# A change to a kernel

A Trainium2 kernel in raw Bass. Each change is traced through the code before it is run; then its result is given, and at the end why.

## The inputs

From the reference program:

~~~python
kernel_name = 'mk_flamingo_gated_d4_seqx_r8_9e8736'
~~~

The reference program's inputs, by name, type and shape:

~~~text
x: float32 [16, 64, 128]
ctx_1024: float32 [16, 64, 128]
itok_BxS_8_8191: int32 [16, 64]
itok_BxS2_1_8191: int32 [16, 64]
mask_BxSxS2_if1: int32 [16, 64, 64]
mask_BxS2_bk0: bool [16, 64]
g_xattn: float32 [4]
g_ffn: float32 [4]
L0_xattn_W: float32 [128, 256]
L0_xattn_b: float32 [128]
L0_ffn_Wq: float32 [128, 256]
L0_ffn_bq: float32 [256]
L0_ffn_bn_gamma: float32 [32]
L0_ffn_bn_beta: float32 [32]
L0_ffn_sub_key0: float32 [32, 16]
L0_ffn_sub_key1: float32 [32, 16]
L0_ffn_expert_down: float32 [128, 128]
L0_ffn_expert_up: float32 [128, 128]
L1_xattn_W_q: float32 [128, 128]
L1_xattn_W_k: float32 [128, 128]
L1_xattn_W_v: float32 [128, 128]
L1_xattn_W_o: float32 [128, 128]
L1_ffn_rW1: float32 [64, 128]
L1_ffn_rb1: float32 [64]
L1_ffn_ln_g: float32 [64]
L1_ffn_ln_b: float32 [64]
L1_ffn_rW2: float32 [8, 64]
L1_ffn_rb2: float32 [8]
L1_ffn_qW: float32 [8, 128, 128]
L1_ffn_qb: float32 [8, 128]
L1_ffn_kW: float32 [8, 128, 128]
L1_ffn_kb: float32 [8, 128]
L1_ffn_vW: float32 [8, 128, 128]
L1_ffn_vb: float32 [8, 128]
L1_ffn_oW: float32 [8, 128, 128]
L1_ffn_ob: float32 [8, 128]
L2_xattn_Wq: float32 [128, 128]
L2_xattn_Wk: float32 [128, 128]
L2_xattn_Wv: float32 [128, 128]
L2_xattn_Wo: float32 [128, 128]
L2_ffn_gate_w: float32 [16, 128]
L2_ffn_w1: float32 [16, 64, 128]
L2_ffn_w3: float32 [16, 64, 128]
L2_ffn_w2: float32 [16, 128, 64]
L2_ffn_sw1: float32 [64, 128]
L2_ffn_sw3: float32 [64, 128]
L2_ffn_sw2: float32 [128, 64]
L3_xattn_ln_x_g: float32 [128]
L3_xattn_ln_x_b: float32 [128]
L3_xattn_ln_l_g: float32 [128]
L3_xattn_ln_l_b: float32 [128]
L3_xattn_q_gamma: float32 [64]
L3_xattn_k_gamma: float32 [64]
L3_xattn_W_q: float32 [128, 128]
L3_xattn_W_kv: float32 [128, 256]
L3_xattn_W_out: float32 [128, 128]
L3_xattn_b_out: float32 [128]
L3_ffn_fast_b: float32 [16, 16]
L3_ffn_w_fc: float32 [512, 128]
L3_ffn_w_proj: float32 [128, 512]
L3_ffn_u: float32 [512, 16]
L3_ffn_v: float32 [16, 128]
L3_ffn_gate: float32 []
~~~

## The kernel

This version passes the check below. Parts that the changes do not touch are left out, as marked.

~~~python
from contextlib import ExitStack
import numpy as np
import concourse.bass as bass
from concourse import mybir
F32 = mybir.dt.float32
I32 = mybir.dt.int32
ACT = mybir.ActivationFunctionType
ALU = mybir.AluOpType
AX = mybir.AxisListType
P = 128
BATCH, SEQ, DIM = 16, 64, 128
TOKENS = BATCH * SEQ
TILES = TOKENS // P
HEADS, HEAD_DIM = 16, 8
HALF = 512
PK_HEADS, PK_KEYS, PK_TOP = 8, 32, 4
PK_EXPERTS = 128
PK_GROUPS = 2 * PK_HEADS
PK_FAR = PK_EXPERTS // PK_KEYS
AE, AE_HID = 8, 64
FE, FE_HID, FE_TOP = 16, 64, 4
PAIRS = FE // 2 + 1
L_HEADS, L_DIM = 2, 64
KEYS = 2 * SEQ
HIDDEN, RANK = 512, 16
CHUNKS = HIDDEN // P
EPS = 1e-5
MASKED = -1e30
SCALE8 = float(HEAD_DIM ** -0.5)
V_COLS = 32
RING_K, RING_Q, RING_V = 4, 8, 5
PAIRS_H = HEADS // 2
POOL_HEADS = 12
PACK = [
    ("ident", P), ("w1t", P), ("w2t", P), ("ones", P),
    ("rows", 5 * P),
    ("pk_wq", 2 * P), ("pk_bq", 2), ("pk_gamma", 1), ("pk_beta", 1), ("pk_keys", 2 * P),
    ("pk_group", 8), ("pk_mean", P), ("pk_down", P), ("pk_up", P),
    ("a1_q", P), ("a1_k", P), ("a1_v", P), ("a1_o", P), ("head_rows", HEADS),
# ... lines 40 to 53 left out
PACK_COLS = _at
GROUPS = ["rows", "pk_up", "head_rows", "e_ob", "e_o", "sink", "f_w2", "b_gate"]
def group_ends():
    return [OFFSET[name][0] + OFFSET[name][1] for name in GROUPS]
def build(nc, d_x, d_ctx, d_ctxt, d_pack, d_gates, d_qpos, d_kpos, d_mask, d_keep, d_out, layers=8):
    ctx = ExitStack()
    with ctx:
        def sb(name, cols, dt=F32):
            return ctx.enter_context(nc.sbuf_tensor(name, [P, cols], dt))
        def sem(name):
            return ctx.enter_context(nc.semaphore(name))
        bank = [ctx.enter_context(nc.psum_tensor(f"bank{i}", [P, HALF], F32)) for i in range(8)]
        pack = sb("pack", PACK_COLS)
        def W(name, a=0, n=None, rows=P):
            at, width = OFFSET[name]
            return pack[0:rows, at + a:at + a + (width if n is None else n)]
        X = sb("X", TOKENS)
        H = sb("H", TOKENS)
        HT = sb("HT", TOKENS)
        CT = sb("ctxT", TOKENS)
        KBD = sb("KBD", RING_K * 2 * HEADS * SEQ)
        SCR = sb("scratch", 16384)
        VM = sb("VM", RING_V * 2 * PAIRS_H * V_COLS)
        QT = sb("QT", RING_Q * P)
        KT = sb("KT", RING_Q * P)
        PB = sb("probs", 2 * HEADS * SEQ)
        PTB = sb("probsT", 2 * HEADS * SEQ)
        OTB = sb("heads_outT", 2 * P)
# ... lines 82 to 86 left out
        rstd = sb("rstd", TILES)
        neghalf = sb("neghalf", 2 * P)
        rowmax = sb("rowmax", HEADS)
        rsum = sb("rsum", 2 * HEADS)
# ... lines 91 to 95 left out
        ND = QT[:, 0:TILES * SEQ]
        MADD = QT[:, TILES * SEQ:2 * TILES * SEQ]
        small = sb("small", 512)
        GATES = sb("expert_gates", TILES * AE)
        GT = H[0:AE, :]
        OB = sb("out_bias", P)
# ... lines 102 to 106 left out
        MV = mv[:, :].rearrange("p (t c) -> p t c", c=2)
        STATS = stats[:, :].rearrange("p (t c) -> p t c", c=6)
# ... lines 109 to 127 left out
        class Order:
            def __init__(self, eng, name):
                self.eng, self.sem, self.n = eng, own[name], 0
            def mark(self, ins):
                ins.then_inc(self.sem, 1)
                self.n += 1
            def settle(self):
                self.eng.wait_ge(self.sem, self.n)
            def link(self, ins):
                self.mark(ins)
                self.settle()
        def end_layer(eng, k):
            eng.drain().then_inc(layer_end, 1)
            eng.wait_ge(layer_end, 5 * (k + 1))
        first_use = {0: (0,), 1: (1,), 2: (2,), 3: (3, 4), 4: (5,), 5: (6,), 6: (7,)}
        def norm_vector(v, order, src, dst, n):
            for t in range(TILES):
                order.mark(v.bn_stats(STATS[:, t, :], src(t)))
            order.settle()
            for t in range(TILES):
                last = v.bn_aggr(MV[:, t, :], STATS[:, t, :])
            last.then_inc(var_ready, 1)
            v.wait_ge(rstd_ready, n + 1)
            for t in range(TILES):
                v.tensor_scalar(dst(t), src(t), MV[:, t, 0:1], rstd[:, t:t + 1], ALU.subtract, ALU.mult)\
                    .then_inc(normed, 1)
        def norm_pool(g, order, n):
            g.wait_ge(var_ready, n + 1)
            order.link(g.tensor_scalar(var_eps[:, :], MV[:, :, 1], EPS, None, ALU.add))
            g.tensor_tensor(rstd[:, :], var_eps[:, :], neghalf[:, 0:TILES], ALU.pow).then_inc(rstd_ready, 1)
        def turn_tensor(pe, src, norm_n, banks=(0, 1)):
            for t in range(TILES):
                pe.wait_ge(normed, TILES * norm_n + t + 1)
                ins = pe.transpose(bank[banks[t // 4]][:, P * (t % 4):P * (t % 4) + P], src(t), ident)
                if t % 4 == 3:
                    ins.then_inc(turned, 1)
        def turn_scalar(a, n, banks=(0, 1)):
            for j in range(2):
                a.wait_ge(turned, 2 * n + j + 1)
                a.copy(HT[:, HALF * j:HALF * j + HALF], bank[banks[j]][:, :]).then_inc(ht_ready, 1)
        def x_tile(t):
            return Xt[:, t, :]
        def h_tile(t):
            return Ht[:, t, :]
        def ht(t, n=1):
            return HT[:, P * t:P * (t + n)]
        def add_to_x(v, k, half, src):
            xs = X[:, HALF * half:HALF * half + HALF]
            return v.scalar_tensor_tensor(xs, src, gate[:, k:k + 1], xs, ALU.mult, ALU.add)
        CS = small[:, 0:BATCH]
        CSB = SCR[:, 0:TOKENS]
        def l0x_vector(v, o):
            v.wait_ge(in_ctx, 16)
            o.link(v.tensor_reduce(CS, CT[:, :].rearrange("p (b s) -> p b s", b=BATCH), AX.X, ALU.add))
            v.tensor_scalar(CSB.rearrange("p (b s) -> p b s", b=BATCH),
                            CS[:, :, None].to_broadcast([P, BATCH, SEQ]), 1.0 / SEQ, None, ALU.mult)\
                .then_inc(ctx_mean, 1)
            v.wait_ge(in_x, 16)
            norm_vector(v, o, x_tile, h_tile, 0)
            v.wait_ge(gate_ready, 1)
            for j in range(2):
                v.wait_ge(l0_out, j + 1)
                add_to_x(v, 0, j, bank[2 + j][:, :])
        def l0x_tensor(pe):
            pe.wait_ge(in_pack[0], 16)
            turn_tensor(pe, h_tile, 0)
            pe.wait_ge(ctx_mean, 1)
            for t in range(TILES):
                pe.wait_ge(ht_ready, t // 4 + 1)
                out = bank[2 + t // 4][:, P * (t % 4):P * (t % 4) + P]
                pe.matmul(out, ht(t), W("w1t"), start=True, stop=False)
                pe.matmul(out, CSB[:, P * t:P * t + P], W("w2t"), start=False, stop=False)
                ins = pe.matmul(out, W("ones", rows=1), W("rows", row_at["b0"], P, rows=1), start=False, stop=True)
                if t % 4 == 3:
                    ins.then_inc(l0_out, 1)
        qa = SCR[:, 0:2048].rearrange("p (a t) -> p a t", a=2)
        qn = SCR[:, 2048:4096].rearrange("p (a t) -> p a t", a=2)
        sq = SCR[:, 4096:6144].rearrange("p (a t) -> p a t", a=2)
        sc = SCR[:, 6144:10240].rearrange("p (t g k) -> p t g k", t=TILES, g=PK_GROUPS)
        mk = SCR[:, 10240:14336].rearrange("p (t g k) -> p t g k", t=TILES, g=PK_GROUPS)
        pw = SCR[:, 14336:16384].rearrange("p (b h i k) -> p b h i k", b=2, h=PK_HEADS, i=PK_FAR)
        gelu_t = SCR[:, 0:1024]
        wg = SCR[:, 2048:3072]
        wexp = SCR[:, 3072:4096].rearrange("p (t e) -> p t e", t=TILES)
        keybd = SCR[:, 14336:14592]
        keysq = SCR[:, 14592:14848]
        pkst = small[:, 0:64]
        n2 = small[:, 64:192]
        rn = small[:, 192:320]
        top8 = small[:, 320:448]
        totals = small[:, 448:464]
        rtot = small[:, 464:480]
        rem = small[:, 480:488]
        near = small[:, 488:496]
        farw = small[:, 496:497]
        p0n = PTB[:, 0:TILES * PK_HEADS * PK_FAR]
        p0nt = p0n[:, :].rearrange("p (t h i) -> p t h i", t=TILES, h=PK_HEADS)
        knorm = PTB[:, 512:512 + 2 * P]
        pk_q, pk_qa = sem("pk_q"), sem("pk_qa")
        pk_keysq, pk_keysum, pk_keyn2, pk_keyr = sem("pk_keysq"), sem("pk_keysum"), sem("pk_keyn2"), sem("pk_keyr")
        pk_keyready = sem("pk_keyready")
        pk_rowstat, pk_stat, pk_qvar, pk_qrstd = sem("pk_rowstat"), sem("pk_stat"), sem("pk_qvar"), sem("pk_qrstd")
        pk_qn, pk_sq, pk_score, pk_norm2 = sem("pk_qn"), sem("pk_sq"), sem("pk_score"), sem("pk_norm2")
        pk_n2, pk_rn, pk_sc, pk_exp = sem("pk_n2"), sem("pk_rn"), sem("pk_sc"), sem("pk_exp")
        pk_p0, pk_pw, pk_w, pk_wt, pk_wg = sem("pk_p0"), sem("pk_pw"), sem("pk_w"), sem("pk_wt"), sem("pk_wg")
        pk_eh, pk_gelu, pk_out, pk_pwread = sem("pk_eh"), sem("pk_gelu"), sem("pk_out"), sem("pk_pwread")
        pk_scread = sem("pk_scread")
        def l0f_keys_vector(v, o):
            v.tensor_tensor(keysq, W("pk_keys"), W("pk_keys"), ALU.mult).then_inc(pk_keysq, 1)
            v.wait_ge(pk_keysum, 1)
            v.tensor_scalar(knorm[:, :], bank[2][:, 0:2 * P], 1e-24, None, ALU.max).then_inc(pk_keyn2, 1)
            v.wait_ge(pk_keyr, 1)
            v.tensor_tensor(keybd, W("pk_keys"), knorm[:, :], ALU.mult).then_inc(pk_keyready, 1)
        def l0f_vector(v, o):
            norm_vector(v, o, x_tile, h_tile, 1)
            l0f_keys_vector(v, o)
            st = pkst[:, 0:24].rearrange("p (a c) -> p a c", a=4)
            agg = pkst[:, 24:28].rearrange("p (a c) -> p a c", a=2)
            for a_ in range(2):
                for j in range(2):
                    v.wait_ge(pk_qa, 2 * a_ + j + 1)
                    o.mark(v.bn_stats(st[:, 2 * a_ + j, :], qa[:, a_, HALF * j:HALF * j + HALF]))
            o.settle()
            for a_ in range(2):
                o.mark(v.bn_aggr(agg[:, a_, :], st[:, 2 * a_:2 * a_ + 2, :].rearrange("p a c -> p (a c)")))
            o.settle()
            msq = pkst[:, 28:30]
            o.link(v.tensor_tensor(msq, agg[:, :, 0], agg[:, :, 0], ALU.mult))
            v.tensor_tensor(agg[:, :, 1], agg[:, :, 1], msq, ALU.add).then_inc(pk_rowstat, 1)
            v.wait_ge(pk_stat, 1)
            stat = pkst[:, 30:32]
            o.link(v.tensor_copy(stat, bank[2][:, 0:2]))
            mean2, qvar = pkst[:, 32:33], pkst[:, 33:34]
            o.link(v.tensor_tensor(mean2, stat[:, 0:1], stat[:, 0:1], ALU.mult))
            o.link(v.tensor_tensor(qvar, stat[:, 1:2], mean2, ALU.subtract))
            v.tensor_scalar(pkst[:, 34:35], qvar, EPS, None, ALU.add).then_inc(pk_qvar, 1)
            v.wait_ge(pk_qrstd, 1)
            scale, shift = pkst[:, 36:37], pkst[:, 37:38]
            o.link(v.tensor_tensor(scale, pkst[:, 35:36], W("pk_gamma"), ALU.mult))
            o.link(v.tensor_tensor(pkst[:, 38:39], stat[:, 0:1], scale, ALU.mult))
            o.link(v.tensor_tensor(shift, W("pk_beta"), pkst[:, 38:39], ALU.subtract))
            for a_ in range(2):
                v.tensor_scalar(qn[:, a_, :], qa[:, a_, :], scale, shift, ALU.mult, ALU.add).then_inc(pk_qn, 1)
            v.wait_ge(pk_norm2, 1)
            v.tensor_scalar(n2, bank[3][:, 0:P], 1e-24, None, ALU.max).then_inc(pk_n2, 1)
            v.wait_ge(pk_rn, 1)
            rng = rn.rearrange("p (t g) -> p t g", t=TILES)
            for t in range(TILES):
                v.wait_ge(pk_score, t + 1)
                v.tensor_tensor(sc[:, t], bank[4 + t % 4][:, :].rearrange("p (g k) -> p g k", g=PK_GROUPS),
                                rng[:, t, :, None].to_broadcast([P, PK_GROUPS, PK_KEYS]), ALU.mult)\
                    .then_inc(pk_sc, 1)
                v.wait_ge(pk_sc, 2 * t + 1)
                for g_ in range(PK_GROUPS):
                    o.mark(v.max(top8[:, 8 * g_:8 * g_ + 8], sc[:, t, g_, :]))
                o.settle()
                fourth = top8.rearrange("p (g k) -> p g k", g=PK_GROUPS)[:, :, PK_TOP - 1:PK_TOP]
                v.tensor_tensor(mk[:, t], sc[:, t], fourth.to_broadcast([P, PK_GROUPS, PK_KEYS]), ALU.is_ge)\
                    .then_inc(pk_sc, 1)
            hh = "p (h c) k -> p h c k"
            for t in range(TILES):
                v.wait_ge(pk_exp, t + 1)
                o.link(v.tensor_tensor(mk[:, t], mk[:, t], sc[:, t], ALU.mult))
                first = mk[:, t].rearrange(hh, c=2)[:, :, 0, :]
                o.mark(v.tensor_reduce(totals, mk[:, t], AX.X, ALU.add))
                o.mark(v.tensor_reduce(rem, first[:, :, PK_FAR:PK_KEYS], AX.X, ALU.add))
                o.settle()
                o.link(v.reciprocal(rtot, totals))
                rt = rtot.rearrange("p (h c) -> p h c", c=2)
                o.mark(v.tensor_tensor(near, rt[:, :, 0], rt[:, :, 1], ALU.mult))
                o.mark(v.tensor_tensor(rem, rem, rt[:, :, 0], ALU.mult))
                o.settle()
                v.tensor_tensor(p0nt[:, t], first[:, :, 0:PK_FAR],
                                near[:, :, None].to_broadcast([P, PK_HEADS, PK_FAR]), ALU.mult).then_inc(pk_p0, 1)
                o.link(v.tensor_reduce(farw, rem, AX.X, ALU.add))
                v.wait_ge(pk_pw, t + 1)
                v.tensor_reduce(wexp[:, t, :], pw[:, t % 2].rearrange("p h i k -> p (i k) h"), AX.X, ALU.add)\
                    .then_inc(pk_pwread, 1)
                v.wait_ge(pk_pwread, t + 1)
                last = wexp[:, t, PK_EXPERTS - 1:PK_EXPERTS]
                v.tensor_tensor(last, last, farw, ALU.add).then_inc(pk_w, 1)
            for j in range(2):
                v.wait_ge(pk_wt, j + 1)
                v.wait_ge(pk_gelu, j + 1)
                v.tensor_tensor(wg[:, HALF * j:HALF * j + HALF], bank[j][:, :],
                                gelu_t[:, HALF * j:HALF * j + HALF], ALU.mult).then_inc(pk_wg, 1)
            for j in range(2):
                v.wait_ge(pk_out, j + 1)
                add_to_x(v, 1, j, bank[4 + j][:, :])
        def l0f_tensor(pe):
            pe.wait_ge(pk_keysq, 1)
            pe.matmul(bank[2][:, 0:2 * P], W("ones"), keysq, start=True, stop=True).then_inc(pk_keysum, 1)
            for j in range(2):
                for a_ in range(2):
                    pass
            for a_ in range(2):
                for j in range(2):
                    pe.wait_ge(ht_ready, 2 * 1 + j + 1)
                    pe.matmul(bank[4 + 2 * a_ + j][:, :], W("pk_wq", P * a_, P), HT[:, HALF * j:HALF * j + HALF],
                              start=True, stop=True).then_inc(pk_q, 1)
            pe.wait_ge(pk_keyn2, 1)
            pe.wait_ge(pk_rowstat, 1)
            agg = pkst[:, 24:28].rearrange("p (a c) -> p a c", a=2)
            for a_ in range(2):
                ins = pe.matmul(bank[2][:, 0:2], W("pk_mean"), agg[:, a_, :], start=(a_ == 0), stop=(a_ == 1))
            ins.then_inc(pk_stat, 1)
            for a_ in range(2):
                pe.wait_ge(pk_sq, a_ + 1)
            for t in range(TILES):
                for a_ in range(2):
                    ins = pe.matmul(bank[3][:, 16 * t + 8 * a_:16 * t + 8 * a_ + 8], sq[:, a_, P * t:P * t + P],
                                    W("pk_group"), start=True, stop=True)
            ins.then_inc(pk_norm2, 1)
            pe.wait_ge(pk_qa, 4)
            pe.wait_ge(pk_keyready, 1)
            for t in range(TILES):
                if t >= 4:
                    pe.wait_ge(pk_sc, 2 * (t - 4) + 1)
                for a_ in range(2):
                    ins = pe.matmul(bank[4 + t % 4][:, 2 * P * a_:2 * P * a_ + 2 * P], qn[:, a_, P * t:P * t + P],
                                    keybd, start=True, stop=True)
                ins.then_inc(pk_score, 1)
            pe.wait_ge(pk_stat, 1)
            for j in range(2):
                if j == 0:
                    pe.wait_ge(pk_qvar, 1)
                if j == 1:
                    pe.wait_ge(pk_n2, 1)
                pe.matmul(bank[2 + j][:, :], W("pk_down"), HT[:, HALF * j:HALF * j + HALF],
                          start=True, stop=True).then_inc(pk_eh, 1)
            for t in range(TILES):
                pe.wait_ge(pk_w, t + 1)
                ins = pe.transpose(bank[t // 4][:, P * (t % 4):P * (t % 4) + P], wexp[:, t, :], ident)
                if t % 4 == 3:
                    ins.then_inc(pk_wt, 1)
            pe.wait_ge(pk_sc, 2 * TILES)
            for t in range(TILES):
                pe.wait_ge(pk_wg, t // 4 + 1)
                ins = pe.matmul(bank[4 + t // 4][:, P * (t % 4):P * (t % 4) + P], wg[:, P * t:P * t + P], W("pk_up"),
                                start=True, stop=True)
                if t % 4 == 3:
                    ins.then_inc(pk_out, 1)
        def l0f_scalar(a):
            for a_ in range(2):
                for j in range(2):
                    a.wait_ge(pk_q, 2 * a_ + j + 1)
                    a.activation(qa[:, a_, HALF * j:HALF * j + HALF], bank[4 + 2 * a_ + j][:, :], ACT.Identity,
                                 bias=W("pk_bq", a_, 1)).then_inc(pk_qa, 1)
            for a_ in range(2):
                a.wait_ge(pk_qn, a_ + 1)
                a.activation(sq[:, a_, :], qn[:, a_, :], ACT.Square).then_inc(pk_sq, 1)
            position_bias_scalar(a)
            for t in range(TILES):
                a.wait_ge(pk_sc, 2 * t + 2)
                a.activation(sc[:, t], sc[:, t], ACT.Exp).then_inc(pk_exp, 1)
            for j in range(2):
                a.wait_ge(pk_eh, j + 1)
                a.activation(gelu_t[:, HALF * j:HALF * j + HALF], bank[2 + j][:, :], ACT.Gelu).then_inc(pk_gelu, 1)
        def l0f_pool(g, o):
            norm_pool(g, o, 1)
            g.wait_ge(pk_keyn2, 1)
            g.tensor_tensor(knorm[:, :], knorm[:, :], neghalf[:, :], ALU.pow).then_inc(pk_keyr, 1)
            g.wait_ge(pk_qvar, 1)
            g.tensor_tensor(pkst[:, 35:36], pkst[:, 34:35], neghalf[:, 0:1], ALU.pow).then_inc(pk_qrstd, 1)
            g.wait_ge(pk_n2, 1)
            g.tensor_tensor(rn, n2, neghalf[:, 0:P], ALU.pow).then_inc(pk_rn, 1)
            position_bias_pool(g)
            for t in range(TILES):
                g.wait_ge(pk_p0, t + 1)
                if t == 0:
                    g.wait_ge(pk_score, TILES)
                if t >= 2:
                    g.wait_ge(pk_pwread, t - 1)
                second = mk[:, t].rearrange("p (h c) k -> p h c k", c=2)[:, :, 1, :]
                shape = [P, PK_HEADS, PK_FAR, PK_KEYS]
                g.tensor_tensor(pw[:, t % 2], p0nt[:, t][:, :, :, None].to_broadcast(shape),
                                second[:, :, None, :].to_broadcast(shape), ALU.mult).then_inc(pk_pw, 1)
        a_proj, a_q, a_k, a_v = sem("a_proj"), sem("a_q"), sem("a_k"), sem("a_v")
        a_kbd = [sem("a_kbd_pool"), sem("a_kbd_scalar")]
        a_s, a_sub, a_exp = sem("a_s"), sem("a_sub"), sem("a_exp")
        a_t, a_r = sem("a_t"), sem("a_r")
        a_norm = [sem("a_norm_pool"), sem("a_norm_vector")]
        a_sum, a_inv, a_max = sem("a_sum"), sem("a_inv"), sem("a_max")
        a_pt = [sem("a_pt0"), sem("a_pt1")]
        a_pv, a_ots, a_out, a_x = sem("a_pv"), sem("a_ots"), sem("a_out"), sem("a_x")
        a_biased, a_sloped = sem("a_biased"), sem("a_sloped")
        rope_q, rope_k = sem("rope_q"), sem("rope_k")
        lead_s, lead_n, lead_t, lead_pv, lead_out = 2, 3, 4, 5, 6
        class Attention:
            def __init__(self, first, experts, tiles_before, gate_k, wq, wk, wv, wo, self_kv, rope=False, biased=False,
                         keys=None):
                self.first, self.experts, self.n = first, experts, experts * TILES
                self.tiles_before, self.gate_k = tiles_before, gate_k
                self.wq, self.wk, self.wv, self.wo = wq, wk, wv, wo
                self.self_kv, self.rope, self.biased, self.keys = self_kv, rope, biased, keys
        spread_keys = SCR[:, 0:8192].rearrange("p (u b h k) -> p u b h k", u=RING_K, b=2, h=HEADS)
        cross1 = Attention(0, 1, 0, 2, "a1_q", "a1_k", "a1_v", "a1_o", False, biased=True, keys=spread_keys)
        moe = Attention(8, AE, 8, 3, "e_q", "e_k", "e_v", "e_o", True, keys=KBDu)
        cross2 = Attention(8 + 8 * AE, 1, 16, 4, None, None, "a2_v", "a2_o", False, rope=True, keys=KBDu)
        bias1 = KBD[:, :].rearrange("p (t h k) -> p t h k", t=TILES, h=HEADS)
        S_BANK, PT_BANK, O_BANK, PJ_BANK, Y_BANK = (0, 1), (2, 3), 4, (5, 6), 7
        PROJECTED = cross1.n + moe.n
        qb_scaled = sb("qb_scaled", AE)
        def attend_tensor(pe, A):
            for s in range(A.n + lead_out + 1):
                i = s - lead_t
                if 0 <= i < A.n:
                    g = A.first + i
                    for half in range(2):
                        pe.wait_ge(a_norm[half], g + 1)
# ... lines 438 to 444 left out
                if 0 <= i < A.n:
                    g = A.first + i
                    if A.rope:
                        pe.wait_ge(rope_q, 2)
# ... lines 449 to 463 left out
                if 0 <= i < A.n:
                    g = A.first + i
                    pe.wait_ge(a_v, g + 1)
                    for half in range(2):
# ... lines 468 to 470 left out
                    for b in range(2):
                        for j in (0, 2, 4, 6, 1, 3, 5, 7):
                            at = 1024 * (g % 2) + P * j + SEQ * b
                            ins = pe.matmul(bank[O_BANK][V_COLS * (j // 2):V_COLS * (j // 2 + 1), SEQ * b:SEQ * b + SEQ],
                                            VMu[:, g % RING_V, b, j, :], PTB[:, at:at + SEQ],
                                            start=(j % 2 == 0), stop=(j % 2 == 1))
                    ins.then_inc(a_pv, 1)
                i = s
                if i < A.n:
                    g, t, e = A.first + i, i // A.experts, i % A.experts
                    if g > 1:
                        pe.wait_ge(a_v, g - 1)
# ... lines 483 to 495 left out
                if 0 <= i < A.n:
                    g, t, e = A.first + i, i // A.experts, i % A.experts
                    pe.wait_ge(a_ots, g + 1)
                    y = bank[Y_BANK][:, 0:P]
# ... lines 500 to 507 left out
        def attend_scalar(a, A):
            for s in range(A.n + lead_pv + 1):
                i = s - 1
                if 0 <= i < A.n:
                    g, e = A.first + i, i % A.experts
                    a.wait_ge(a_proj, g + 1)
                    pj, q0 = bank[PJ_BANK[g % 2]], P * (g % RING_Q)
# ... lines 515 to 546 left out
                if 0 <= i < A.n:
                    g = A.first + i
                    for half in range(2):
                        a.wait_ge(a_t, 2 * g + half + 1)
                        if g >= 2:
                            a.wait_ge(a_pv, g - 1)
                        at = 1024 * (g % 2) + HALF * half
                        a.copy(PTB[:, at:at + HALF], bank[PT_BANK[half]][:, :]).then_inc(a_pt[half], 1)
                i = s - lead_pv
                if 0 <= i < A.n:
                    g = A.first + i
                    a.wait_ge(a_pv, g + 1)
                    if g >= 2:
# ... lines 560 to 562 left out
                if 0 <= i < A.n:
                    g = A.first + i
                    for half in range(2):
                        a.wait_ge(a_sub, 2 * g + half + 1)
                        at = 1024 * (g % 2) + HALF * half
                        a.activation(PB[:, at:at + HALF], PB[:, at:at + HALF], ACT.Exp).then_inc(a_exp, 1)
        def attend_vector(v, o, A):
            for s in range(lead_s, A.n + lead_out + 2):
                i = s - lead_n
                if 0 <= i < A.n:
                    g, t, e = A.first + i, i // A.experts, i % A.experts
                    probs = PB[:, 1024 * (g % 2):1024 * (g % 2) + 1024].rearrange("p (h k) -> p h k", h=HEADS)
                    r = rsum[:, 8 * (g % 2):8 * (g % 2) + 8]
                    sums = (rsum[:, 16:24], rsum[:, 24:32])
                    gated = GATES[:, AE * t + e:AE * t + e + 1] if A.experts > 1 else W("ones", 0, 1)
                    for half in range(2):
                        v.wait_ge(a_exp, 2 * g + half + 1)
                        v.tensor_reduce(sums[half], probs[:, 8 * half:8 * half + 8], AX.X, ALU.add)\
                            .then_inc(a_sum, 1)
                    for half in range(2):
                        v.wait_ge(a_sum, 2 * g + half + 1)
                        if A.biased:
                            o.link(v.tensor_scalar(sums[half], sums[half], 1.0, None, ALU.add))
                        v.reciprocal(sums[half], sums[half]).then_inc(a_inv, 1)
                    v.wait_ge(a_inv, 2 * g + 1)
                    v.tensor_scalar(r, sums[0], gated, None, ALU.mult).then_inc(a_r, 1)
                    v.wait_ge(a_inv, 2 * g + 2)
                    v.scalar_tensor_tensor(probs[:, 8:16], probs[:, 8:16], gated,
                                           sums[1][:, :, None].to_broadcast([P, 8, SEQ]), ALU.mult, ALU.mult)\
                        .then_inc(a_norm[1], 1)
                i = s - lead_s
                if 0 <= i < A.n:
                    g = A.first + i
                    parts = []
                    for half in range(2):
# ... lines 598 to 601 left out
                    for half, (probs, scores, m) in enumerate(parts):
                        v.wait_ge(a_s, 2 * g + half + 1)
                        if A.biased:
                            if g >= 2 and half == 0:
                                v.wait_ge(a_t, 2 * (g - 1))
                            v.tensor_tensor(probs, scores, bias1[:, i, 8 * half:8 * half + 8, :], ALU.add)\
                                .then_inc(a_biased, 1)
                            v.wait_ge(a_biased, 2 * i + half + 1)
                            scores = probs
                        v.tensor_reduce(m, scores, AX.X, ALU.max).then_inc(a_max, 1)
                    if g >= 2 and not A.biased:
                        v.wait_ge(a_t, 2 * (g - 1))
                    for half, (probs, scores, m) in enumerate(parts):
                        v.wait_ge(a_max, 2 * g + half + 1)
                        v.tensor_tensor(probs, probs if A.biased else scores, m[:, :, None].to_broadcast([P, 8, SEQ]),
                                        ALU.subtract).then_inc(a_sub, 1)
                i = s - lead_out - 1
                if 0 <= i < A.n and i % A.experts == A.experts - 1:
                    g, t = A.first + i, i // A.experts
                    v.wait_ge(a_out, g + 1)
                    v.scalar_tensor_tensor(Xt[:, t, :], bank[Y_BANK][:, 0:P], gate[:, A.gate_k:A.gate_k + 1],
                                           Xt[:, t, :], ALU.mult, ALU.add).then_inc(a_x, 1)
        def attend_pool(gp, A):
            for s in range(A.n + lead_n):
                i = s - 1
                if 0 <= i < A.n:
                    g = A.first + i
                    if A.rope:
                        gp.wait_ge(rope_k, 2)
# ... lines 631 to 634 left out
                    keys = KT[:, P * (g % RING_Q):P * (g % RING_Q) + P].rearrange("p (b k) -> p b k", b=2)
                    shape = [P, 2, POOL_HEADS, SEQ]
                    gp.tensor_tensor(A.keys[:, g % RING_K, :, 0:POOL_HEADS, :], keys[:, :, None, :].to_broadcast(shape),
                                     W("head_rows", 0, POOL_HEADS)[:, None, :, None].to_broadcast(shape), ALU.mult)\
                        .then_inc(a_kbd[0], 1)
                i = s - lead_n
                if 0 <= i < A.n:
                    g = A.first + i
                    gp.wait_ge(a_r, g + 1)
                    at = 1024 * (g % 2)
                    probs = PB[:, at:at + HALF].rearrange("p (h k) -> p h k", h=8)
                    r = rsum[:, 8 * (g % 2):8 * (g % 2) + 8]
                    gp.tensor_tensor(probs, probs, r[:, :, None].to_broadcast([P, 8, SEQ]), ALU.mult)\
                        .then_inc(a_norm[0], 1)
        def l1x_vector(v, o):
            norm_vector(v, o, x_tile, h_tile, 2)
            attend_vector(v, o, cross1)
        def l1x_pool(g, o):
            norm_pool(g, o, 2)
            attend_pool(g, cross1)
        bias_heads = bias1.rearrange("p t h k -> p h t k")
        def position_bias_scalar(a):
            for h in range(HEADS):
                ins = a.mul(bias_heads[:, h], ND.rearrange("p (t k) -> p t k", t=TILES),
                            float(np.float32((2.0 ** (-8.0 / HEADS)) ** (h + 1))))
            ins.then_inc(a_sloped, 1)
        def position_bias_pool(g):
            g.wait_ge(a_sloped, 1)
            for t in range(TILES):
                g.tensor_tensor(bias1[:, t], bias1[:, t],
                                MADD[:, SEQ * t:SEQ * t + SEQ][:, None, :].to_broadcast([P, HEADS, SEQ]), ALU.add)
        r_h, r_turned, r_relu, r_logits, r_sub, r_exp = (sem("r_h"), sem("r_turned"), sem("r_relu"), sem("r_logits"),
                                                         sem("r_sub"), sem("r_exp"))
# ... lines 668 to 674 left out
        def pick(v, o, logits, n, top, sub_sem, exp_sem, out, buf):
# ... lines 676 to 678 left out
            for t in range(TILES):
                o.mark(v.max(m8t[:, t, :], lt[:, t, :]))
            o.settle()
            o.mark(v.tensor_tensor(mt, lt, m8t[:, :, top - 1:top].to_broadcast([P, TILES, n]), ALU.is_ge))
            v.tensor_tensor(et, lt, m8t[:, :, 0:1].to_broadcast([P, TILES, n]), ALU.subtract).then_inc(sub_sem, 1)
            v.wait_ge(exp_sem, 1)
            o.settle()
# ... lines 686 to 689 left out
        def l1f_vector(v, o):
            norm_vector(v, o, x_tile, h_tile, 3)
            v.tensor_scalar(qb_scaled[:, :], W("e_qb"), SCALE8, None, ALU.mult).then_inc(r_ob, 1)
            v.wait_ge(r_h, 1)
            norm_vector(v, o, lambda t: bank[2][:, AE_HID * t:AE_HID * (t + 1)],
                        lambda t: r1[:, AE_HID * t:AE_HID * (t + 1)], 4)
            v.wait_ge(r_logits, 1)
            gt = GATES[:, :].rearrange("p (t e) -> p t e", t=TILES)
            pick(v, o, bank[3][:, 0:TILES * AE].rearrange("p (t e) -> p t e", t=TILES), AE, 2, r_sub, r_exp, gt,
                 (lg, lge, msk, m8)).then_inc(r_gates, 1)
            v.wait_ge(r_gates, 1)
            attend_vector(v, o, moe)
# ... lines 702 to 764 left out
        def l2x_vector(v, o):
            norm_vector(v, o, x_tile, h_tile, 5)
            for r in range(4):
# ... lines 768 to 773 left out
                def by_batch(x):
                    return x.rearrange("p (b s) -> p b s", b=8)
# ... lines 776 to 778 left out
                v.tensor_tensor(by_batch(t_sin[:, at:at + HALF]), by_batch(bank[3 + 2 * (r % 2)][:, :]),
                                W(f"sin{src}")[:, None, :].to_broadcast(shape), ALU.mult).then_inc(rp_b, 1)
            attend_vector(v, o, cross2)
        def l2x_pool(g, o):
            norm_pool(g, o, 5)
            for r in range(4):
                g.wait_ge(rp_b, r + 1)
                at = HALF * (r % 2)
                dst, ready = (KT, rope_k) if r < 2 else (QT, rope_q)
                g.tensor_tensor(dst[:, at:at + HALF], t_cos[:, at:at + HALF], t_sin[:, at:at + HALF], ALU.add)\
                    .then_inc(ready, 1)
            attend_pool(g, cross2)
# ... lines 791 to 800 left out
        def l2f_vector(v, o):
# ... lines 802 to 809 left out
            for r in range(2 * PAIRS):
# ... lines 811 to 818 left out
                if not shared:
                    v.wait_ge(f_gated, r + 1)
                    v.tensor_tensor(dst, bank[4 + r % 2][:, :], g_, ALU.mult).then_inc(f_act, 1)
            for j in range(2):
                v.wait_ge(f_out, j + 1)
# ... lines 824 to 897 left out
        def l3x_vector(v, o):
# ... lines 899 to 914 left out
            o.link(v.tensor_reduce(ss, sq3.rearrange("p (g d) -> p g d", d=L_DIM), AX.X, ALU.add))
            v.tensor_scalar(ssc, ss, 1.0 / L_DIM, 1e-16, ALU.mult, ALU.max).then_inc(l_sq, 1)
            v.wait_ge(l_rn, 1)
            o.link(v.tensor_scalar(rr[:, 0:16], rr[:, 0:16], float(L_DIM ** -0.5), None, ALU.mult))
            for src, at, n in ((qq, 0, 16), (kk, 16, 32)):
                x = src.rearrange("p (g d) -> p g d", d=L_DIM)
                v.tensor_tensor(x, x, rr[:, at:at + n, None].to_broadcast([P, n, L_DIM]), ALU.mult).then_inc(l_qkn, 1)
            p3 = pp.rearrange("p (h t j) -> p h t j", h=L_HEADS, t=TILES)
            for r in range(4):
# ... lines 924 to 930 left out
            for t in range(TILES):
# ... lines 932 to 935 left out
                v.tensor_tensor(on3[:, P * t:P * t + P].rearrange("p (h d) -> p h d", h=L_HEADS), o3[:, :, 0:L_DIM],
                                r_[:, :, None].to_broadcast([P, L_HEADS, L_DIM]), ALU.mult).then_inc(l_on, 1)
            for j in range(2):
                v.wait_ge(l_y, j + 1)
                add_to_x(v, 6, j, bank[6 + j][:, :])
        def l3x_pool(g, o):
            norm_pool(g, o, 7)
            norm_pool(g, o, 8)
            norm_pool(g, o, 9)
            g.wait_ge(l_sq, 1)
            g.tensor_tensor(rr, ssc, neghalf[:, 0:48], ALU.pow).then_inc(l_rn, 1)
        def l3x_tensor(pe):
            for n, src in ((8, h2), (9, h3)):
# ... lines 949 to 1017 left out
        def l3x_scalar(a):
            for n in range(2):
                for j in range(2):
# ... lines 1021 to 1023 left out
                    a.activation(dst, bank[2 * n + j][:, :].rearrange("p (b s) -> p b s", b=8), ACT.Identity,
                                 bias=b_, scale=g_).then_inc(l_cat, 1)
            for j in range(2):
                a.wait_ge(l_q, j + 1)
# ... lines 1028 to 1070 left out
        def l3f_vector(v, o):
            norm_vector(v, o, x_tile, h_tile, 10)
            def ternary(w, total, n, scale, half, neg, out, shape=None):
                def s(x):
                    return x if shape is None else x[:, None, :].to_broadcast(shape)
                o.link(v.tensor_scalar(scale, total, 1.0 / n, 1e-5, ALU.mult, ALU.max))
                o.link(v.tensor_scalar(half, scale, -0.5, None, ALU.mult))
                o.link(v.tensor_tensor(neg, w, s(half), ALU.is_lt))
                o.link(v.tensor_scalar(half, scale, 0.5, None, ALU.mult))
                o.link(v.tensor_tensor(out, w, s(half), ALU.is_gt))
                o.link(v.tensor_tensor(out, out, neg, ALU.subtract))
                return v.tensor_tensor(out, out, s(scale), ALU.mult)
            v.wait_ge(b_sum, 1)
            o.link(ternary(W("b_fc"), bank[2][:, :], P, wscale, whalf, wneg, weff))
            v.wait_ge(b_m, 1)
            v.scalar_tensor_tensor(weff, bank[3][:, :], W("b_gate"), weff, ALU.mult, ALU.add).then_inc(b_w, 1)
            v.wait_ge(b_sum2, 1)
            shape = [P, CHUNKS, P]
            def by_chunk(x):
                return x.rearrange("p (c d) -> p c d", c=CHUNKS)
# ... lines 1091 to 1131 left out
        def l3f_scalar(a):
            a.activation(wabs, W("b_fc"), ACT.Abs).then_inc(b_abs, 1)
            a.activation(pabs, W("b_proj"), ACT.Abs).then_inc(b_abs, 1)
            a.wait_ge(b_t1, 1)
            a.copy(t1, bank[3][0:RANK, :]).then_inc(b_t1s, 1)
            turn_scalar(a, 8)
            for r in range(2 * CHUNKS):
                at = HALF * (r % 2)
                a.wait_ge(b_h, r + 1)
                if r >= 2:
                    a.wait_ge(b_r2, r - 1)
                a.activation(rl[:, at:at + HALF], bank[(2, 3)[r % 2]][:, :], ACT.Relu).then_inc(b_relu, 1)
# ... lines 1144 to 1148 left out
            def load_pack(g):
                sp.dma_start(pack[:, ends[g]:ends[g + 1]], d_pack[:, ends[g]:ends[g + 1]]).then_inc(in_pack[g], 16)
# ... lines 1151 to 1171 left out
        def _(g):
            o = Order(g, "pool")
            g.memset(neghalf[:, :], -0.5).then_inc(consts, 1)
            g.wait_ge(consts, 1)
            for k in range(8):
# ... lines 1177 to 1274 left out
def lay_out(i):
    f = {k: np.asarray(v) for k, v in i.items()}
    blocks = {}
    def put(name, a, rows=P):
        a = np.asarray(a, np.float32) if a.dtype == np.float32 else a
        full = np.zeros((P, OFFSET[name][1]), np.float32)
        full[0:a.shape[0], 0:a.shape[1]] = a
        blocks[name] = full
    def col(a):
        return a.reshape(-1, 1)
# ... lines 1285 to 1335 left out
    cos = np.tile(np.cos(angle).T, (2 * HEADS, 1))
    sin = np.sin(angle).T
    sin = np.tile(np.concatenate([-sin, sin]), (HEADS, 1))
# ... lines 1339 to 1368 left out
    def by_tile(a):
        return np.ascontiguousarray(a.reshape(TILES, P, -1).transpose(1, 0, 2).reshape(P, -1))
# ... lines 1371 to 1381 left out
def kernel(**inputs):
    import concourse.bacc as _bacc
    from concourse.bass_utils import run_bass_kernel_spmd as _run
    nc = _bacc.Bacc("TRN2", target_bir_lowering=False, num_devices=1)
    arrays = {f"in_{name}": a for name, a in lay_out(inputs).items()}
    args = [nc.dram_tensor(name, a.shape, mybir.dt.from_np(a.dtype), kind="ExternalInput").ap()
            for name, a in arrays.items()]
    out = nc.dram_tensor("out", (TOKENS, DIM), F32, kind="ExternalOutput").ap()
    build(nc, *args, out)
    r = _run(nc, [arrays], core_ids=[0])
    return r.results[0]["out"].reshape(BATCH, SEQ, DIM)
~~~

## The check

Each version is built for the chip and then run in the instruction-level simulator with its race detector on. The run must end, and the outputs must be finite and agree with the reference within bounds. A version can fail by a data race, a semaphore race, a deadlock, NaN or inf, wrong values, a read of memory that it has not written, or a refusal by the build. The simulator fills memory that was never written with NaN and refuses most reads of bytes that still belong to an earlier tile.

## Change 1, to the kernel above

~~~diff
--- before.py
+++ after.py
@@ -219,10 +219,10 @@
         rtot = small[:, 464:480]
         rem = small[:, 480:488]
         near = small[:, 488:496]
-        farw = small[:, 496:497]
+        farw = small[:, 496:504]
         p0n = PTB[:, 0:TILES * PK_HEADS * PK_FAR]
         p0nt = p0n[:, :].rearrange("p (t h i) -> p t h i", t=TILES, h=PK_HEADS)
-        knorm = PTB[:, 512:512 + 2 * P]
+        knorm = PTB[:, 512:512 + 2 * PK_KEYS]
         pk_q, pk_qa = sem("pk_q"), sem("pk_qa")
         pk_keysq, pk_keysum, pk_keyn2, pk_keyr = sem("pk_keysq"), sem("pk_keysum"), sem("pk_keyn2"), sem("pk_keyr")
         pk_keyready = sem("pk_keyready")
@@ -231,13 +231,15 @@
         pk_n2, pk_rn, pk_sc, pk_exp = sem("pk_n2"), sem("pk_rn"), sem("pk_sc"), sem("pk_exp")
         pk_p0, pk_pw, pk_w, pk_wt, pk_wg = sem("pk_p0"), sem("pk_pw"), sem("pk_w"), sem("pk_wt"), sem("pk_wg")
         pk_eh, pk_gelu, pk_out, pk_pwread = sem("pk_eh"), sem("pk_gelu"), sem("pk_out"), sem("pk_pwread")
-        pk_scread = sem("pk_scread")
+        pk_mask, pk_chosen = sem("pk_mask"), sem("pk_chosen")
         def l0f_keys_vector(v, o):
             v.tensor_tensor(keysq, W("pk_keys"), W("pk_keys"), ALU.mult).then_inc(pk_keysq, 1)
             v.wait_ge(pk_keysum, 1)
-            v.tensor_scalar(knorm[:, :], bank[2][:, 0:2 * P], 1e-24, None, ALU.max).then_inc(pk_keyn2, 1)
+            v.tensor_scalar(knorm, bank[2][:, 0:2 * PK_KEYS], 1e-24, None, ALU.max).then_inc(pk_keyn2, 1)
             v.wait_ge(pk_keyr, 1)
-            v.tensor_tensor(keybd, W("pk_keys"), knorm[:, :], ALU.mult).then_inc(pk_keyready, 1)
+            shape = [P, 4, 2 * PK_KEYS]
+            v.tensor_tensor(keybd.rearrange("p (h k) -> p h k", h=4), W("pk_keys").rearrange("p (h k) -> p h k", h=4),
+                            knorm[:, None, :].to_broadcast(shape), ALU.mult).then_inc(pk_keyready, 1)
         def l0f_vector(v, o):
             norm_vector(v, o, x_tile, h_tile, 1)
             l0f_keys_vector(v, o)
@@ -271,41 +273,45 @@
             v.wait_ge(pk_norm2, 1)
             v.tensor_scalar(n2, bank[3][:, 0:P], 1e-24, None, ALU.max).then_inc(pk_n2, 1)
             v.wait_ge(pk_rn, 1)
+            o.link(v.reciprocal(rn, rn))
             rng = rn.rearrange("p (t g) -> p t g", t=TILES)
-            for t in range(TILES):
-                v.wait_ge(pk_score, t + 1)
-                v.tensor_tensor(sc[:, t], bank[4 + t % 4][:, :].rearrange("p (g k) -> p g k", g=PK_GROUPS),
-                                rng[:, t, :, None].to_broadcast([P, PK_GROUPS, PK_KEYS]), ALU.mult)\
-                    .then_inc(pk_sc, 1)
-                v.wait_ge(pk_sc, 2 * t + 1)
-                for g_ in range(PK_GROUPS):
-                    o.mark(v.max(top8[:, 8 * g_:8 * g_ + 8], sc[:, t, g_, :]))
-                o.settle()
-                fourth = top8.rearrange("p (g k) -> p g k", g=PK_GROUPS)[:, :, PK_TOP - 1:PK_TOP]
-                v.tensor_tensor(mk[:, t], sc[:, t], fourth.to_broadcast([P, PK_GROUPS, PK_KEYS]), ALU.is_ge)\
-                    .then_inc(pk_sc, 1)
-            hh = "p (h c) k -> p h c k"
-            for t in range(TILES):
-                v.wait_ge(pk_exp, t + 1)
-                o.link(v.tensor_tensor(mk[:, t], mk[:, t], sc[:, t], ALU.mult))
-                first = mk[:, t].rearrange(hh, c=2)[:, :, 0, :]
-                o.mark(v.tensor_reduce(totals, mk[:, t], AX.X, ALU.add))
-                o.mark(v.tensor_reduce(rem, first[:, :, PK_FAR:PK_KEYS], AX.X, ALU.add))
-                o.settle()
-                o.link(v.reciprocal(rtot, totals))
-                rt = rtot.rearrange("p (h c) -> p h c", c=2)
-                o.mark(v.tensor_tensor(near, rt[:, :, 0], rt[:, :, 1], ALU.mult))
-                o.mark(v.tensor_tensor(rem, rem, rt[:, :, 0], ALU.mult))
-                o.settle()
-                v.tensor_tensor(p0nt[:, t], first[:, :, 0:PK_FAR],
-                                near[:, :, None].to_broadcast([P, PK_HEADS, PK_FAR]), ALU.mult).then_inc(pk_p0, 1)
-                o.link(v.tensor_reduce(farw, rem, AX.X, ALU.add))
-                v.wait_ge(pk_pw, t + 1)
-                v.tensor_reduce(wexp[:, t, :], pw[:, t % 2].rearrange("p h i k -> p (i k) h"), AX.X, ALU.add)\
-                    .then_inc(pk_pwread, 1)
-                v.wait_ge(pk_pwread, t + 1)
-                last = wexp[:, t, PK_EXPERTS - 1:PK_EXPERTS]
-                v.tensor_tensor(last, last, farw, ALU.add).then_inc(pk_w, 1)
+            fourth = top8.rearrange("p (g k) -> p g k", g=PK_GROUPS)[:, :, PK_TOP - 1:PK_TOP]
+            for step in range(TILES + 2):
+                t = step
+                if t < TILES:
+                    v.wait_ge(pk_score, t + 1)
+                    v.tensor_tensor(sc[:, t], bank[4 + t % 4][:, :].rearrange("p (g k) -> p g k", g=PK_GROUPS),
+                                    rng[:, t, :, None].to_broadcast([P, PK_GROUPS, PK_KEYS]), ALU.mult)\
+                        .then_inc(pk_sc, 1)
+                    v.wait_ge(pk_sc, t + 1)
+                    for g_ in range(PK_GROUPS):
+                        o.mark(v.max(top8[:, 8 * g_:8 * g_ + 8], sc[:, t, g_, :]))
+                    o.settle()
+                    v.tensor_tensor(mk[:, t], sc[:, t], fourth.to_broadcast([P, PK_GROUPS, PK_KEYS]), ALU.is_ge)\
+                        .then_inc(pk_mask, 1)
+                t = step - 1
+                if 0 <= t < TILES:
+                    v.wait_ge(pk_chosen, t + 1)
+                    first = mk[:, t].rearrange("p (h c) k -> p h c k", c=2)[:, :, 0, :]
+                    o.mark(v.tensor_reduce(totals, mk[:, t], AX.X, ALU.add))
+                    o.mark(v.tensor_reduce(rem, first[:, :, PK_FAR:PK_KEYS], AX.X, ALU.add))
+                    o.settle()
+                    o.link(v.reciprocal(rtot, totals))
+                    rt = rtot.rearrange("p (h c) -> p h c", c=2)
+                    o.mark(v.tensor_tensor(near, rt[:, :, 0], rt[:, :, 1], ALU.mult))
+                    o.mark(v.tensor_tensor(rem, rem, rt[:, :, 0], ALU.mult))
+                    o.settle()
+                    v.tensor_tensor(p0nt[:, t], first[:, :, 0:PK_FAR],
+                                    near[:, :, None].to_broadcast([P, PK_HEADS, PK_FAR]), ALU.mult).then_inc(pk_p0, 1)
+                    o.mark(v.tensor_reduce(farw[:, t:t + 1], rem, AX.X, ALU.add))
+                t = step - 2
+                if 0 <= t < TILES:
+                    v.wait_ge(pk_pw, t + 1)
+                    v.tensor_reduce(wexp[:, t, :], pw[:, t % 2].rearrange("p h i k -> p (i k) h"), AX.X, ALU.add)\
+                        .then_inc(pk_pwread, 1)
+                    v.wait_ge(pk_pwread, t + 1)
+                    last = wexp[:, t, PK_EXPERTS - 1:PK_EXPERTS]
+                    v.tensor_tensor(last, last, farw[:, t:t + 1], ALU.add).then_inc(pk_w, 1)
             for j in range(2):
                 v.wait_ge(pk_wt, j + 1)
                 v.wait_ge(pk_gelu, j + 1)
@@ -317,9 +323,6 @@
         def l0f_tensor(pe):
             pe.wait_ge(pk_keysq, 1)
             pe.matmul(bank[2][:, 0:2 * P], W("ones"), keysq, start=True, stop=True).then_inc(pk_keysum, 1)
-            for j in range(2):
-                for a_ in range(2):
-                    pass
             for a_ in range(2):
                 for j in range(2):
                     pe.wait_ge(ht_ready, 2 * 1 + j + 1)
@@ -342,7 +345,7 @@
             pe.wait_ge(pk_keyready, 1)
             for t in range(TILES):
                 if t >= 4:
-                    pe.wait_ge(pk_sc, 2 * (t - 4) + 1)
+                    pe.wait_ge(pk_sc, t - 3)
                 for a_ in range(2):
                     ins = pe.matmul(bank[4 + t % 4][:, 2 * P * a_:2 * P * a_ + 2 * P], qn[:, a_, P * t:P * t + P],
                                     keybd, start=True, stop=True)
@@ -360,7 +363,7 @@
                 ins = pe.transpose(bank[t // 4][:, P * (t % 4):P * (t % 4) + P], wexp[:, t, :], ident)
                 if t % 4 == 3:
                     ins.then_inc(pk_wt, 1)
-            pe.wait_ge(pk_sc, 2 * TILES)
+            pe.wait_ge(pk_sc, TILES)
             for t in range(TILES):
                 pe.wait_ge(pk_wg, t // 4 + 1)
                 ins = pe.matmul(bank[4 + t // 4][:, P * (t % 4):P * (t % 4) + P], wg[:, P * t:P * t + P], W("pk_up"),
@@ -373,12 +376,14 @@
                     a.wait_ge(pk_q, 2 * a_ + j + 1)
                     a.activation(qa[:, a_, HALF * j:HALF * j + HALF], bank[4 + 2 * a_ + j][:, :], ACT.Identity,
                                  bias=W("pk_bq", a_, 1)).then_inc(pk_qa, 1)
+            position_bias_scalar(a)
             for a_ in range(2):
                 a.wait_ge(pk_qn, a_ + 1)
                 a.activation(sq[:, a_, :], qn[:, a_, :], ACT.Square).then_inc(pk_sq, 1)
-            position_bias_scalar(a)
-            for t in range(TILES):
-                a.wait_ge(pk_sc, 2 * t + 2)
+            a.wait_ge(pk_n2, 1)
+            a.activation(rn, n2, ACT.Sqrt).then_inc(pk_rn, 1)
+            for t in range(TILES):
+                a.wait_ge(pk_mask, t + 1)
                 a.activation(sc[:, t], sc[:, t], ACT.Exp).then_inc(pk_exp, 1)
             for j in range(2):
                 a.wait_ge(pk_eh, j + 1)
@@ -386,22 +391,24 @@
         def l0f_pool(g, o):
             norm_pool(g, o, 1)
             g.wait_ge(pk_keyn2, 1)
-            g.tensor_tensor(knorm[:, :], knorm[:, :], neghalf[:, :], ALU.pow).then_inc(pk_keyr, 1)
+            g.tensor_tensor(knorm, knorm, neghalf[:, 0:2 * PK_KEYS], ALU.pow).then_inc(pk_keyr, 1)
             g.wait_ge(pk_qvar, 1)
             g.tensor_tensor(pkst[:, 35:36], pkst[:, 34:35], neghalf[:, 0:1], ALU.pow).then_inc(pk_qrstd, 1)
-            g.wait_ge(pk_n2, 1)
-            g.tensor_tensor(rn, n2, neghalf[:, 0:P], ALU.pow).then_inc(pk_rn, 1)
             position_bias_pool(g)
-            for t in range(TILES):
-                g.wait_ge(pk_p0, t + 1)
-                if t == 0:
-                    g.wait_ge(pk_score, TILES)
-                if t >= 2:
-                    g.wait_ge(pk_pwread, t - 1)
-                second = mk[:, t].rearrange("p (h c) k -> p h c k", c=2)[:, :, 1, :]
-                shape = [P, PK_HEADS, PK_FAR, PK_KEYS]
-                g.tensor_tensor(pw[:, t % 2], p0nt[:, t][:, :, :, None].to_broadcast(shape),
-                                second[:, :, None, :].to_broadcast(shape), ALU.mult).then_inc(pk_pw, 1)
+            for step in range(TILES + 1):
+                t = step
+                if t < TILES:
+                    g.wait_ge(pk_exp, t + 1)
+                    g.tensor_tensor(mk[:, t], mk[:, t], sc[:, t], ALU.mult).then_inc(pk_chosen, 1)
+                t = step - 1
+                if 0 <= t < TILES:
+                    g.wait_ge(pk_p0, t + 1)
+                    if t >= 2:
+                        g.wait_ge(pk_pwread, t - 1)
+                    second = mk[:, t].rearrange("p (h c) k -> p h c k", c=2)[:, :, 1, :]
+                    shape = [P, PK_HEADS, PK_FAR, PK_KEYS]
+                    g.tensor_tensor(pw[:, t % 2], p0nt[:, t][:, :, :, None].to_broadcast(shape),
+                                    second[:, :, None, :].to_broadcast(shape), ALU.mult).then_inc(pk_pw, 1)
         a_proj, a_q, a_k, a_v = sem("a_proj"), sem("a_q"), sem("a_k"), sem("a_v")
         a_kbd = [sem("a_kbd_pool"), sem("a_kbd_scalar")]
         a_s, a_sub, a_exp = sem("a_s"), sem("a_sub"), sem("a_exp")
~~~

### Trace

1. The diff, hunk by hunk.
   - `farw` becomes `small[:, 496:504]`, one column per tile. `knorm` shrinks to `PTB[:, 512:576]`.
   - Semaphore `pk_scread` goes; `pk_mask` and `pk_chosen` come.
   - `l0f_keys_vector`: 64 columns of bank 2 are clamped, and `keybd` is formed with `knorm` broadcast over four head blocks.
   - `l0f_vector`: a `reciprocal` of `rn`; two tile loops become one skewed loop of `TILES + 2` steps. `pk_sc` now counts once per tile.
   - `l0f_tensor`: an empty loop goes; waits on `pk_sc` become `t - 3` and `TILES`.
   - `l0f_scalar`: `position_bias_scalar` moves before the squares; a `Sqrt` writes `rn`; `Exp` waits on `pk_mask`.
   - `l0f_pool`: the `rn` power goes; the product `mk * sc` arrives; the `pw` loop is skewed; `g.wait_ge(pk_score, TILES)` goes.

2. `farw` and `knorm`. `small` has 512 columns and `near` ends at 496, so 496:504 is free. `knorm` at `PTB` 512:576 misses `p0n`, which is 8*8*4 = 256 columns from 0. Both fit.

3. Is a 64-column norm enough for 256 key columns? The same `keybd` serves `a_` = 0 and `a_` = 1, so heads 0-3 and 4-7 share keys. The column order inside one half is (h, c, k) with 4*2*32 = 256, as the reshaping of the scores into `PK_GROUPS` shows. That all four heads share keys rests on `lay_out`, which is partly left out; nothing printed contradicts it. The views are [P,4,64] on both sides, legal for VectorE. The chain `pk_keysum`, `pk_keyn2`, `pk_keyr`, `pk_keyready` keeps its order.

4. `rn`: ScalarE waits `pk_n2` ≥ 1 and writes all 128 columns with `Sqrt`; VectorE waits `pk_rn` ≥ 1, then `o.link(v.reciprocal(rn, rn))`, which settles before `rng` is read. The clamp at 1e-24 gives a square root near 1e-12 and a finite reciprocal. PE's own wait on `pk_n2` is undisturbed. Closed by the `o.link`.

5. `position_bias_scalar` earlier: it reads `ND` and writes `bias1`, which is all of `KBD`. Does it lose a wait it needed? It used to follow `pk_qn`; it now follows `pk_q` ≥ 4. No printed line of `l0f_vector`, `l0f_tensor` or `l0f_pool` writes `ND` or `KBD` before that point, and `end_layer` separates layer 0. The producer of `ND` is in a part left out, so nothing more is drawn from it. Pool reaches `g.wait_ge(a_sloped, 1)` after `pk_qrstd`, so VectorE can still produce `pk_qn`; no cycle arises here.

6. Vector loop, first trips.
   - Step 0: `pk_score` ≥ 1, `sc[0]` written, `pk_sc` = 1, sixteen `max`, settle, mask, `pk_mask` = 1.
   - Step 1: `sc[1]`, `pk_sc` = 2, `pk_mask` = 2; then `pk_chosen` ≥ 1, totals, `p0nt[0]`, `pk_p0` = 1, `farw[:, 0]`.
   - Step 2: `sc[2]`, `pk_sc` = 3, mask 2; tile 1's `p0`; then `v.wait_ge(pk_pw, 1)` for tile 0.
   - Step 9: only tile 7's last part, `pk_pw` ≥ 8.
   
   ScalarE runs exp t after mask t, so the overwrite of `sc[t]` follows the mask's reading. Pool multiplies `mk[t]` after exp t, and VectorE reads it after `pk_chosen`. Each step waits only on work of the same or an earlier step, so the loop does not deadlock: pool's `pw` of tile t needs chosen t+1, whose mask VectorE makes before waiting for `pk_pw` ≥ t+1.

7. `farw[:, 7]`: marked at step 8 with no settle before its use at step 9. Between them VectorE waits `pk_pwread` ≥ 8, signalled by a later VectorE instruction. The Trainium skill's PSUM page calls VectorE's queue strict FIFO, and that completion lies behind the earlier reduce. This closes.

8. `wexp` occupies `SCR` 3072:4096, the same columns as `qn[:, 1, :]`. It is now written while scores are still being computed. Can a write reach a tile PE has not read? `wexp[:, t]` covers 3072+128t to 3200+128t, exactly `qn[:, 1]` of tile t. It is written at step t+2, after that step's or an earlier `v.wait_ge(pk_score, ...)`; for t = 0 the count seen is 3. Tile t's matmuls have completed by then. Closed by the per-tile score wait.

9. `pw` is `SCR` 14336:16384, buffer 0 being 14336:15360. `keybd` is `SCR[:, 14336:14592]`, untouched by the diff, and lies inside buffer 0 (heads 0 and 1 of it). Who keeps pool from overwriting `keybd` while PE still reads it? The old code had `if t == 0: g.wait_ge(pk_score, TILES)`; that is removed.
   
   In the new pool loop, step 1 waits `pk_exp` ≥ 2, computes `mk[1]`, waits `pk_p0` ≥ 1, and writes `pw[:, 0]`. The strongest score count implied is `pk_score` ≥ 2, which VectorE saw at its step 1. `pk_pwread` is not waited for at t = 0.
   
   PE reads `keybd` as the moving operand for every tile: t = 0..3 without a `pk_sc` wait, t = 4 after `pk_sc` ≥ 1, t = 5 after 2, t = 6 after 3, t = 7 after 4. Nothing orders the readings for t = 2..6 against pool's write. Tile 6 needs only `sc[2]` from VectorE step 2, before that step's `pk_pw` wait, so it may fall on either side of the write.

10. Tile 7 is worse: `pk_sc` = 4 comes from VectorE step 3, and step 2 ends with `v.wait_ge(pk_pw, 1)`. So pool's first `pw` write precedes tile 7's matmuls on every schedule, and tile 7's scores use probabilities in place of keys. That alone would yield finite wrong values. The unordered pairs of step 9 come with it in the same run and are reached at or before that point.

11. Other places. The second buffer, `pw[:, 1]` at 15360, misses `keybd` and `keysq`. `keysq` at 14592 was read before `pk_keysum`. `pe.wait_ge(pk_sc, t - 3)` gives 1 for t = 4 and matches the new count; banks 4 to 7 are drained before reuse. The final `pe.wait_ge(pk_sc, TILES)` equals 8 and is reached.

12. Weighing: the certain fault is pool's `pw[:, 0]` write over live `keybd`. Its unordered accesses against PE's readings of tiles 2 to 6 exist on every schedule and are what a race detector meets; the wrong scores of tile 7 would show only at the final comparison. The forecast is a data race in SBUF between GpSimd's write and TensorE's reads.

Verdict before the run: it fails with a data race (chance of passing: 3 in 100).

### Result

The version failed with a data race.

~~~text
RaceCondition: Single-core race (core 0)
WRITE(scratch) without proper synchronization with prior op READ(scratch) which is PE instruction #75, but this WRITE is only synchronized with PE instructions through #67.
Prior Instruction I-3108 :  PE Matmult out=[dt.float32@bank5_set+256:[[512, 128], [1, 256]]] in=[dt.float32@scratch_set+14336:[[16384, 128], [1, 256]], dt.float32@scratch_set+3712:[[16384, 128], [1, 128]]] start_tensor_calc=True stop_tensor_calc=True tile_size=(128, 128) tile_position=(0, 0)  update:S[pk_score]++1
Current Instruction I-126 :  PL TensorTensor wait:S[pk_p0]>=1 out=[dt.float32@scratch_set+14336:[[16384, 128], [1, 1024]]] in=[dt.float32@probsT_set:[[2048, 128], [1, 32], [0, 32]], dt.float32@scratch_set+10272:[[16384, 128], [64, 8], [0, 4], [1, 32]]] op=AluOpType.mult  update:S[pk_pw]++1
~~~

## Trying a fix

Step 9 found it. PE #75 reads `scratch` 14336 as `keybd`; its other operand at 3712 makes it tile 5, `a_` = 1. Pool's order reaches #67, tile 1, matching `pk_score` ≥ 2. The repair moves `keybd`: restoring the removed wait would close the cycle behind step 10.

~~~diff
--- before.py
+++ after.py
@@ -210,5 +210,5 @@
         wg = SCR[:, 2048:3072]
         wexp = SCR[:, 3072:4096].rearrange("p (t e) -> p t e", t=TILES)
-        keybd = SCR[:, 14336:14592]
+        keybd = PTB[:, 512 + 2 * PK_KEYS:512 + 2 * PK_KEYS + 2 * P]
         keysq = SCR[:, 14592:14848]
         pkst = small[:, 0:64]
~~~

`keybd` takes `PTB` 576:832, clear of `p0n` (0:256) and `knorm` (512:576), inside 2048 columns. Pool's `pw` no longer touches it; `keysq` stays in `pw[:, 0]` but is read before `pk_keysum`. Attention writes `PTB` only after the layer's end. The risks are a left-out use of columns 768:832, or wrong values from a key order in `lay_out` that step 3 could not confirm. Both look unlikely. Chance of passing: 90 in 100.

The patched version passed the check.

The run confirms that with `keybd` in `PTB` 576:832 the check passes, including the key order that step 3 left open. The patch cures the fault: the two uses no longer share bytes, no order is added, and the skewed loops stay whole. It gives up 256 columns of `PTB` during this layer. That attention writes `PTB` only after the layer's end, and that nothing else uses these columns, rests partly on left-out lines; the run bears it out in the simulator only. `keysq` needs no move, since `pk_keysum` orders its reading. The patched version was not run on a chip.

## Why change 1 failed

The rule is that two engines' accesses to shared bytes, at least one of them a write, need an order made by semaphores, directly or through other engines; it comes from the message and from the Trainium skill's overview. Before the change, `if t == 0: g.wait_ge(pk_score, TILES)` held pool until all eight score tiles were done, so sharing the space was safe. The old `g.wait_ge(pk_p0, t + 1)` gave the same order, because VectorE finished its whole first loop, up to `pk_score` ≥ 8, before it first raised `pk_p0`. The fault therefore needs the skewed loop as well as the removed wait: in that loop `pk_p0` ≥ 1 implies only `pk_score` ≥ 2. A chip would be harmed: its engines run unsynchronized, and tile 7's scores would read `pw` for keys, by the waits of step 10 (not run).

The trace in hindsight. The forecast was right, and step 9 decided it: the removed wait, the overlap and the implied score count all hold, and the message's tile lies in the step's range. Step 10's second fault, tile 7 scored after the overwrite, follows from the code, and no run shows it separately; the patched version lacks it, since `keybd` is outside `pw`. Step 3 rested on `lay_out`, and step 5 left the producer of `ND` open; the patched version, which keeps both changes, settles them in the simulator only.

To carry over. When a change removes a wait or reorders loops that other waits rely on, list every buffer that shares bytes with the accesses behind those waits, and count what the remaining waits still imply about the conflicting reads and writes on other engines.
